# A change to a kernel

A Trainium2 kernel in raw Bass. Each change is traced through the code before it is run; then its result is given, and at the end why.

## The inputs

From the reference program:

~~~python
kernel_name = 'mk_decoder_postln_d1_seqx_r4_a7d312'
~~~

The reference program's inputs, by name, type and shape:

~~~text
x: float32 [16, 128, 256]
ctx_1024: float32 [16, 128, 256]
L0_attn_A: float32 [64, 64]
L0_attn_Bw: float32 [64, 256]
L0_attn_Bb: float32 [64]
L0_attn_Cw: float32 [256, 64]
L0_attn_Cb: float32 [256]
L0_attn_Dw: float32 [256, 256]
L0_attn_Db: float32 [256]
L0_attn_W_ih: float32 [384, 256]
L0_attn_b_ih: float32 [384]
L0_attn_W_hh: float32 [384, 128]
L0_attn_b_hh: float32 [384]
L0_attn_proj_w: float32 [256, 128]
L0_attn_proj_b: float32 [256]
L0_attn_gate_w: float32 [2, 256]
L0_attn_gate_b: float32 [2]
L0_xattn_Wq: float32 [256, 256]
L0_xattn_Wk: float32 [256, 256]
L0_xattn_Wv: float32 [256, 256]
L0_ffn_gate_w: float32 [256, 8]
L0_ffn_gate_b: float32 [8]
L0_ffn_w1: float32 [8, 256, 1024]
L0_ffn_b1: float32 [8, 1024]
L0_ffn_w2: float32 [8, 1024, 256]
L0_ffn_b2: float32 [8, 256]
~~~

## The kernel

This version passes the check below. Parts that the changes do not touch are left out, as marked.

~~~python
from contextlib import ExitStack
import concourse.bass as bass
from concourse import mybir
F32 = mybir.dt.float32
U32 = mybir.dt.uint32
F16 = mybir.dt.float16
BF16 = mybir.dt.bfloat16
ALU = mybir.AluOpType
ACT = mybir.ActivationFunctionType
AX = mybir.AxisListType
B, N, D = 16, 128, 256
SSM, RNN = 64, 128
FF, E = 1024, 8
S = B * N
CAP = int(1.25 * S / E)
CT = -(-CAP // 128)
P = 128
ST = P // B
TILES = S // P
CH = 2 * ST
CHUNKS = N // CH
HD = D // P
# ... lines 23 to 26 left out
W_TOP = 2.0 ** 7
TINY = 1e-24
PAIRS = ((0, 0), (1, 0), (0, 1))
V_FIRST = (1, 3, 9, 11)
V_EARLY = len(V_FIRST)
V_SLOTS = (2, 4, 6, 7, 9, 11)
PIECES = ("k0", "k1", "k2", "k3", "k4", "k5", "v0", "v1", "k6", "v2", "k7", "v3", "v4", "v5", "v6", "v7")
HI_STEP = (1, 1, 2, 2, 3, 3, 4, 5, 5, 6, 8, 8, 9, 10, 12, 13)
LO_STEP = (2, 3, 4, 5, 6, 6, 7, 7, 8, 8, 9, 9, 10, 13, 13, 14)
RET_DOWN = 2.0 ** -8
PE_WARM = 6
CC = {}
_at = 0
for _name, _w in (("ident", P), ("cosq", N), ("sinq", N), ("cosk", N), ("sink", N), ("mask", N),
# ... lines 41 to 45 left out
def mk_decoder_kernel(nc, xtok, xT, ctxT, consts, AbE, BwT, CwE, DwT, W_ihT, b_rows, bsel, iota, W_hhT, projT,
                      gateT, gate_b, WqT, WkT, WvT, rgwT, rgb, w1, b1, w2, b2, out):
    x2_d = nc.dram_tensor("x2_d", (S, D), F32, kind="Internal").ap()
    ybuf = nc.dram_tensor("ybuf", (2 * S, D), F32, kind="Internal").ap()
    with ExitStack() as ctx:
        def sb(name, shape, dt=F32):
            return ctx.enter_context(nc.sbuf_tensor(name, shape, dt))
# ... lines 53 to 69 left out
        pw = sb("pw", [RNN, D])
        bz = sb("bz", [3 * 32, RNN + D])
        bzp = sb("bzp", [3 * 32, RNN + D], BF16)
        bzq = sb("bzq", [3 * 32, RNN + D], BF16)
        bst = sb("bst", [3 * 32, 512], F16)
        iota16 = sb("iota16", [P, P + E * CT], F16)
        ones16 = sb("ones16", [3 * 32, P], F16)
        gw = sb("gw", [P, HD, 2])
        gb = sb("gb", [P, 2])
        wq = sb("wq", [P, HD, D])
# ... lines 80 to 90 left out
        xfin_t = [sb(f"xfin_t{j}", [P, HD, P]) for j in range(2)]
        xres = [sb(f"xres{j}", [P, D]) for j in range(2)]
        hist = [sb(f"hist{j}", [RNN, ST * 2 * B]) for j in range(2)]
# ... lines 94 to 121 left out
        cq = sb("cq", [P, 2 * N])
        gxs = sb("gxs", [P, 2])
        s1a = sb("s1a", [P, D])
        s1b = sb("s1b", [P, D])
        st1 = sb("st1", [P, 6])
# ... lines 127 to 132 stand in the diff
        tm = sb("tm", [P, 4, 2 * P])
        wsq = tm[:, 0:HD, :]
        qr = sb("qr", [P, HD, 2 * P])
        qp = [sb(f"qp{i}", [P, HD, 2 * P], F16) for i in range(2)]
        ret = sb("ret", [P, B, CH])
        rp = [sb(f"rp{i}", [P, B, CH], F16) for i in range(2)]
# ... lines 139 to 141 left out
        mv2 = sb("mv2", [P, 2, 2])
        ve2 = sb("ve2", [P, 2])
        rs2 = sb("rs2", [P, 2])
        x2 = sb("x2", [P, TILES, D])
# ... lines 146 to 200 left out
        zero = sb("zero", [P, D])
# ... lines 202 to 207 left out
        bank = [ctx.enter_context(nc.psum_tensor(f"bank{i}", [P, 512], F32)) for i in range(8)]
        RZ = bank[0:2]
        NS = bank[2:4]
        FB = bank[4]
        QB = bank[5]
        TB = bank[6]
        SC = bank[7]
        NW = 2 * ST * B
        names = ("w_hh w_k w_v w_rec w_fin w_att w_late w_in w_sel pz_ready c_load ctx_load0 ctx_load1 ctx_load2 ctx_load3 xin0 xin1 xfin0 xfin1 xres0 xres1 "
# ... lines 217 to 225 stand in the diff
        def ev(ap):
            return ap.rearrange("p (c two) -> p c two", two=2)[:, :, 0]
        def od(ap):
            return ap.rearrange("p (c two) -> p c two", two=2)[:, :, 1]
        def k_products(i):
            return ktm if i % 2 == 0 else x2[:].rearrange("p k d -> p (k d)")[:, 0:2048].rearrange("p (a b) -> p a b", a=4)
# ... lines 232 to 241 left out
        def halves(bk):
            return bk[:, 0:2 * (P + E)].rearrange("p (h c) -> p h c", h=2)[:, :, 0:P]
# ... lines 244 to 249 left out
        def _(sp):
# ... lines 251 to 318 left out
            for r in range(3):
                sp.wait_ge(q[f"ost{r}"], 16 * len(range(r, CHUNKS, 3)))
        @block.gpsimd
        def _(pool):
            def rot_k(i):
                pool.wait_ge(q["k_mul"], 4 * (i + 1))
                t = k_products(i)
                pool.tensor_tensor(kT[:, 0, bass.ts(i, 512)], t[:, 0, :], t[:, 1, :], ALU.subtract).then_inc(q["k_rot"], 1)
                pool.tensor_tensor(kT[:, 1, bass.ts(i, 512)], t[:, 2, :], t[:, 3, :], ALU.add).then_inc(q["k_rot"], 1)
            def rstd(var, eps, out_, ready, done, scratch, n):
                pool.wait_ge(var, n)
                pool.tensor_tensor(scratch[0], scratch[1], epst[:, 0:scratch[0].shape[-1]], ALU.add).then_inc(eps, 1)
                pool.wait_ge(eps, n)
# ... lines 332 to 368 stand in the diff
            pool.wait_ge(q["init_v"], INIT_V)
# ... lines 370 to 385 stand in the diff
                w = slice(j * TILES, (j + 1) * TILES)
                pool.wait_ge(q["hi1_ready"], j + 1)
                pool.tensor_tensor(hit[:, w, :], hi1[:, w, :], con("tok").unsqueeze(2).to_broadcast([P, TILES, E * CT]),
# ... lines 389 to 393 left out
            pool.wait_ge(q["x2_st"], 16 * CHUNKS)
# ... lines 395 to 443 left out
        def _(act):
            def rec(g, j, s):
                t = CH * g + ST * j + s
                act.wait_ge(q["rz_ready"], t + 1)
                nc.scalar.activation(od(rzb[:]), RZ[j][:, s * 2 * B:(s + 1) * 2 * B], ACT.Sigmoid).then_inc(q["r_ready"], 1)
# ... lines 449 to 471 stand in the diff
            def w_square(i):
                if i == 0:
# ... lines 474 to 479 left out
                nc.scalar.activation(wsq, (wq, wk, wv)[i][:], ACT.Square, accum_out=sq[:, i:i + 1]).then_inc(q["wsqs"], 1)
            def v_out(b):
                act.wait_ge(q["v_mm"], b + 1)
                nc.scalar.copy(vt[:, b, :], v_bank(b)[:, 0:D]).then_inc(q["v_copy"], 1)
# ... lines 484 to 490 left out
            def high(piece):
                i = int(piece[1:])
                if piece[0] == "k":
                    act.wait_ge(q["k_rot"], i + 1)
                    dst, src, k = kp[0][:, i % 2, bass.ts(i // 2, 512)], kT[:, i % 2, bass.ts(i // 2, 512)], 1
                else:
# ... lines 497 to 517 stand in the diff
                        if 2 <= s < 10:
                            c_square(2 * s - 4)
# ... lines 520 to 526 stand in the diff
                        if s == 1:
                            act.wait_ge(q["scl_done"], 1)
                        for n, piece in enumerate(PIECES):
                            if HI_STEP[n] == s:
                                high(piece)
            act.dma_start(wih[:], W_ihT.rearrange("(h p) r -> p h r", p=P)).then_inc(q["w_in"], 16)
            act.dma_start(whh[:], W_hhT).then_inc(q["w_hh"], 16)
            act.dma_start(bst[:], bsel).then_inc(q["w_sel"], 16)
# ... lines 535 to 547 stand in the diff
                        act.wait_ge(q[f"w{p // 2 + 1}l{j}"], 16 * i + 16)
                    src = quarter(w1t[j], w2t[j], p)
                    if p > 1 or not (isinstance(e, int) and e == 0):
# ... lines 551 to 556 left out
            def w_high(e, j, p):
                if p == 0:
                    act.wait_ge(q["wscl_ready"], 4 * e + 1)
                nc.scalar.activation(quarter(w1p[j][0], w2p[j][0], p), quarter(w1t[j], w2t[j], p), ACT.Copy,
                                     scale=wscl[j][:, p // 2:p // 2 + 1]).then_inc(q["w_hi"], 1)
            def exponentials(part, a, b):
# ... lines 563 to 569 stand in the diff
            squares(0, 0, 0)
            exponentials(1, TILES - 4, TILES)
            squares(1, 1, 0)
            def rows_high(e, j):
                act.wait_ge(q["xtr_ready"], e + 1)
                for h in range(HD):
                    nc.scalar.copy(xp[j][0][:, h, :], bank[h][:, 0:CAP]).then_inc(q["xhi_ready"], 1)
            def hidden(e, j, f):
# ... lines 578 to 582 left out
                nc.scalar.activation(h32[:, f % 4, :], bank[2 + f % 4][:, 0:CAP], ACT.Relu,
                                     bias=b1s[j][:, f:f + 1]).then_inc(q["h32_ready"], 1)
            def expert(i, j):
# ... lines 586 to 599 left out
                for h in range(HD):
                    nc.scalar.activation(yT[:, h, :], bank[6 + h][:, 0:CAP], ACT.Identity, scale=wund[j][:],
                                         bias=b2t[:, bass.ds(e * HD + h, 1)]).then_inc(q["yT_ready"], 1)
# ... lines 603 to 610 left out
            def weighted(c):
                act.wait_ge(q[f"yl{c}"], 32)
                nc.scalar.activation(yg[c][:, 0, :], yg[c][:, 0, :], ACT.Copy, scale=wt[:, 0, 2 * c:2 * c + 1]).then_inc(q["c_w"], 1)
            weighted(0)
            weighted(1)
            for c in range(CHUNKS):
# ... lines 617 to 621 left out
                for i in range(2):
                    last = nc.scalar.activation(ot[c % 3][:, i, :], cb[(2 * c + i) % 4], ACT.Identity,
                                                bias=nm3[:, c, i:i + 1], scale=rs3[:, c, i:i + 1])
                last.then_inc(q["o_ready"], 1)
        @block.tensor
        def _(pe):
            def mm(out_, lhsT, rhs, start=True, stop=True):
# ... lines 629 to 634 stand in the diff
                mm(RZ[j][:, 0:NW], bzq[:, 0:RNN], bst[:, 0:NW], start, False)
                return mm(NS[j][:, 0:NW], bzq[:, 0:RNN], bst[:, NW:2 * NW], start, False)
            def in_half(j, h):
                for i in range(3):
                    if i < 2:
                        o = RZ[j][:, 0:NW].rearrange("p (s i b) -> p i s b", i=2, b=B)[:, i]
# ... lines 641 to 644 left out
            def in_b(j):
                in_half(j, 1).then_inc(q["in_done"], 1)
            def rec(g, j, s, first=False):
# ... lines 648 to 656 left out
                if first:
# ... lines 658 to 661 left out
                    mm(NS[j][:, NW:NW + 16], ones16[:], no[:, 0:16], False, False).then_inc(q["ns_ready"], 1)
# ... lines 663 to 669 left out
                pe.wait_ge(q["h2_done"], t + 1)
# ... lines 671 to 673 left out
            def fin_a(n, j):
                pe.wait_ge(q[f"xfin{j}"], 16 * ((n - j) // 2 + 1) if isinstance(n, int) else 8 * n + (16 - 8 * j))
                if not isinstance(n, int) or n >= 1:
# ... lines 677 to 689 stand in the diff
                    for h in range(HD):
                        last = mm(TB[:, h * 256 + j * P:h * 256 + (j + 1) * P], x1[j][:, h * P:(h + 1) * P], con("perm"))
                last.then_inc(q["x1tr_ready"], 1)
            def q_proj(c, o):
                if o == 0:
# ... lines 695 to 702 stand in the diff
                    pe.wait_ge(q["x2_ready"], 2 * c + 1)
                if part == 0:
                    pe.wait_ge(q["ql_ready"], 2 * c + 2)
                for b in range(part * B // 2, (part + 1) * B // 2):
                    for i, (x, y, h) in enumerate((x, y, h) for x, y in PAIRS for h in range(HD)):
                        last = mm(bk[:].rearrange("p (c x) -> p c x", c=2)[:, :, b * CH:(b + 1) * CH], kp[x][:, h, b * N:(b + 1) * N],
                                  twice(of_batch(qp[y][:, h, :], b)), i == 0, i == 5)
                if part == 1:
                    last.then_inc(q["sc_ready"], 1)
            def mix(c, part, drain=False):
                bk = (NS[1], RZ[1]) if drain else (QB, SC)
                if part == 0:
                    pe.wait_ge(q["rl_ready"], c + 1)
                for b in range(part * B // 2, (part + 1) * B // 2):
                    for h in range(HD):
                        for i, (x, y) in enumerate(PAIRS):
                            last = mm(bk[h][:].rearrange("p (c j b t) -> p c j b t", c=2, j=2, b=B)[:, :, :, b, :],
                                      vp[x][:, b, h * P:(h + 1) * P], twice(rp[y][:, b, :]), i == 0, i == 2)
                if part == 1:
                    last.then_inc(q["pv_ready"], 1)
            def back(c):
                pe.wait_ge(q["res_ready"], 2 * c + 2)
                for j, bk in enumerate((QB, SC)):
                    for h in range(HD):
                        last = mm(bk[:, h * P:h * P + P + E], sT[:, h, j * P:(j + 1) * P], rgi[:, h, :], h == 0, h == 1)
                last.then_inc(q["back_ready"], 1)
# ... lines 729 to 736 left out
            def v_mm(b):
# ... lines 738 to 741 left out
                elif b > 0:
                    pe.wait_ge(q["v_copy"], b if b < V_EARLY else b - 1)
                for h in range(HD):
                    last = mm(v_bank(b)[:, 0:D], ctxb[:, h, b * N:(b + 1) * N], wv[:, h, :], h == 0, h == 1)
                last.then_inc(q["v_mm"], 1)
            def sums():
# ... lines 748 to 761 stand in the diff
                        pe.wait_ge(q["wsplit"], 2)
# ... lines 763 to 802 stand in the diff
                            pe.wait_ge(q["w_k"], 16)
# ... lines 804 to 807 left out
                        if s in V_FIRST:
# ... lines 809 to 815 stand in the diff
                        if s == 15:
                            pe.wait_ge(q["kv_lo"], 16)
            no = zero[:].bitcast(F16)[0:3 * 32, :]
# ... lines 819 to 826 left out
            in_b(0)
            pe.wait_ge(q["bsplit"], 4)
            pe.wait_ge(q["w_sel"], 32)
# ... lines 830 to 849 stand in the diff
            q_proj(c, 1)
            mix(c - 1, 1)
            scores(c, 0, True)
            scores(c, 1, True)
            back(c - 1)
            mix(c, 0, True)
            mix(c, 1, True)
            pe.wait_ge(q["x2_ready"], 2 * c + 1)
            back(c)
            pe.wait_ge(q["rt"], RT_CUM)
# ... lines 860 to 862 left out
            last.then_inc(q["rmm"], 1)
# ... lines 864 to 946 left out
        def _(dve):
            def rec(g, j, s):
# ... lines 949 to 952 left out
                nc.vector.tensor_tensor_scan(ub[:], rzb[:, 0:2 * B], NS[j][:, s * 32:s * 32 + 32], 0.0,
                                             ALU.mult, ALU.add).then_inc(q["npre_ready"], 1)
                nc.vector.tensor_scalar(ev(mb[:]), od(rzb[:, 2 * B:4 * B]), hneg[:, 0:1], hup[:, 0:1], ALU.mult, ALU.add)
                nc.vector.tensor_tensor(od(mb[:]), od(rzb[:, 2 * B:4 * B]), h_of(pj, ps), ALU.mult).then_inc(q["zh_ready"], 1)
# ... lines 957 to 961 left out
                nc.vector.tensor_tensor_scan(h1[:], nb[:], mb[:], 0.0, ALU.mult, ALU.add).then_inc(q["h1_done"], 1)
                nc.vector.tensor_tensor_scan(hist[j][:, s * 32:(s + 1) * 32], nb[:], mb[:], 0.0, ALU.mult, ALU.add).then_inc(q["hist_done"], 1)
                dve.wait_ge(q["hist_done"], t + 1)
                nc.vector.tensor_tensor(h2[:], h_of(j, s), od(h1[:]), ALU.subtract).then_inc(q["h2_done"], 1)
# ... lines 966 to 971 stand in the diff
                    dve.wait_ge(q["fuse_a"], n + 1)
                    nc.vector.scalar_tensor_tensor(s1b[:], FB[:, D:2 * D], gxs[:, 1:2], s1a[:], ALU.mult, ALU.add).then_inc(q["fuse_b"], 1)
            def stats_1(n):
                dve.wait_ge(q["fuse_b"], n + 1)
                nc.vector.bn_stats(st1[:], s1b[:]).then_inc(q["stat1"], 1)
                dve.wait_ge(q["init_v"], INIT_V)
                dve.wait_ge(q["stat1"], n + 1)
                nc.vector.bn_aggr(mv1[:], st1[:]).then_inc(q["var1"], 1)
# ... lines 980 to 992 stand in the diff
                    nc.vector.tensor_tensor(qp[1][:, h, :], qr[:, h, :], qp[0][:, h, :], ALU.subtract).then_inc(q["ql_ready"], 1)
            def ret_low(c):
                dve.wait_ge(q["rh_ready"], c + 1)
                nc.vector.tensor_tensor(rp[1][:], ret[:], rp[0][:], ALU.subtract).then_inc(q["rl_ready"], 1)
            def decay(c, bk=SC):
                dve.wait_ge(q["sc_ready"], c + 1)
                m = con("mask")[:, bass.ts(c, CH)].unsqueeze(1).to_broadcast([P, B, CH])
                nc.vector.tensor_tensor(ret[:], bk[:, 0:B * CH].rearrange("p (b t) -> p b t", t=CH), m,
                                        ALU.mult).then_inc(q["ret_ready"], 1)
            def residual(c, h, bk=(QB, SC)):
                if h == 0:
                    dve.wait_ge(q["x1R_ready"], c + 1)
                    dve.wait_ge(q["pv_ready"], c + 1)
                nc.vector.scalar_tensor_tensor(sT[:, h, :], bk[h][:, 0:256], und[:, 2:3], x1R[:, h, :],
                                               ALU.mult, ALU.add).then_inc(q["res_ready"], 1)
            def stats_2(c):
                dve.wait_ge(q["back_ready"], c + 1)
                for i, bk in enumerate((QB, SC)):
                    for h in range(HD):
                        last = nc.vector.bn_stats(st2[:, i, h, :], halves(bk)[:, h, :])
                last.then_inc(q["stat2"], 1)
            def var_2(c):
                dve.wait_ge(q["init_v"], INIT_V)
                dve.wait_ge(q["stat2"], c + 1)
                for i in range(2):
                    last = nc.vector.bn_aggr(mv2[:, i, :], st2[:, i, :, :])
                last.then_inc(q["var2"], 1)
            def logits(c, j):
                if j == 0:
                    dve.wait_ge(q["rstd2"], c + 1)
                bk = (QB, SC)[j]
                nc.vector.scalar_tensor_tensor(lg[:, bass.ds(2 * c + j, 1), :].rearrange("p o e -> p (o e)"), bk[:, P:P + E], rs2[:, j:j + 1],
                                               rgbt[:], ALU.mult, ALU.add).then_inc(q["lg_ready"], 1)
            def norm_2(c, j):
                bk = (QB, SC)[j]
                nc.vector.tensor_scalar(x2[:, bass.ds(2 * c + j, 1), :].rearrange("p o (h d) -> p (o h) d", h=HD), halves(bk), mv2[:, j, 0:1],
                                        rs2[:, j:j + 1], ALU.subtract, ALU.mult).then_inc(q["x2_ready"], 1)
# ... lines 1030 to 1050 left out
                nc.vector.tensor_scalar(nrm[:], nrm[:], TINY, None, ALU.max).then_inc(q["nrm_done"], 1)
# ... lines 1052 to 1055 left out
            def tables():
                dve.wait_ge(q["scl_done"], 1)
                nc.vector.tensor_scalar(cq[:], cst[:, CC["cosq"][0]:CC["sinq"][1]], scl[:, 0:1], None, ALU.mult).then_inc(q["scl_done"], 1)
# ... lines 1059 to 1063 left out
            def low(n):
                i = int(PIECES[n][1:])
                dve.wait_ge(q["kv_hi"], n + 1)
                if PIECES[n][0] == "k":
                    w = bass.ts(i // 2, 512)
                    dst, src, first, k = kp[1][:, i % 2, w], kT[:, i % 2, w], kp[0][:, i % 2, w], 1
                else:
# ... lines 1071 to 1077 stand in the diff
                        if s == 0:
# ... lines 1079 to 1110 stand in the diff
                        if s == 10:
                            dve.wait_ge(q["w_fin"], 16 * 5)
# ... lines 1113 to 1119 stand in the diff
                            scales()
                        if s == 10:
                            tables()
                        for n in range(len(PIECES)):
                            if LO_STEP[n] == s:
                                low(n)
            nc.vector.memset(ones16[:], 1.0).then_inc(q["pz_ready"], 1)
            nc.vector.memset(zero[:], 0.0).then_inc(q["pz_ready"], 1)
            nc.vector.memset(rzb[:], 0.0).then_inc(q["init_v"], 1)
            nc.vector.memset(nb[:], 0.0).then_inc(q["init_v"], 1)
            nc.vector.memset(hist[1][:], 0.0).then_inc(q["init_v"], 1)
# ... lines 1131 to 1138 left out
            nc.vector.tensor_tensor(bzr, bz[:], bzp[:], ALU.subtract).then_inc(q["bsplit"], 1)
# ... lines 1140 to 1144 left out
            nc.vector.tensor_tensor(bzq[64:96, :], bzr[64:96, :], bzq[64:96, :], ALU.subtract).then_inc(q["bsplit"], 1)
# ... lines 1146 to 1155 left out
            nc.vector.scalar_tensor_tensor(whp[1][:], whh[:], hdown[:, 0:1], whp[0][:], ALU.mult, ALU.subtract).then_inc(q["wsplit"], 1)
            dve.wait_ge(q["init_p"], INIT_P)
            nc.vector.memset(h1[:], 0.0).then_inc(q["h1_done"], 1)
# ... lines 1159 to 1168 stand in the diff
            fuse(n, 1, 0)
            fuse(n, 1, 1)
            decay(c - 1)
            stats_1(n)
            norm_1(n, 1)
            step = [0]
            def then(ins):
                step[0] += 1
                ins.then_inc(q["rt"], 1)
                dve.wait_ge(q["rt"], step[0])
            def soften(a, b, part):
                def bk(ap):
                    return ap.unsqueeze(2).to_broadcast([P, b - a, E])
                t = slice(a, b)
                dve.wait_ge(q["lg_ready"], b)
# ... lines 1184 to 1186 left out
                dve.wait_ge(q["ract"], part + 1)
# ... lines 1188 to 1360 left out
def _constants():
# ... lines 1362 to 1372 left out
    scale = base[None, :].astype(np.float64) ** (pos[:, None] / 512.0)
# ... lines 1374 to 1446 left out
~~~

## The check

Each version is built for the chip and then run in the instruction-level simulator with its race detector on. The run must end, and the outputs must be finite and agree with the reference within bounds. A version can fail by a data race, a semaphore race, a deadlock, NaN or inf, wrong values, a read of memory that it has not written, or a refusal by the build. The simulator fills memory that was never written with NaN and refuses most reads of bytes that still belong to an earlier tile.

## Change 1, to the kernel above

~~~diff
--- before.py
+++ after.py
@@ -127,6 +127,10 @@
         mv1 = sb("mv1", [P, 2])
         ve1 = sb("ve1", [P, 1])
         rs1 = sb("rs1", [P, 1])
+        ng1 = sb("ng1", [P, 1])
+        nm1 = sb("nm1", [P, 1])
+        ng2 = sb("ng2", [P, 2])
+        nm2 = sb("nm2", [P, 2])
         x1 = [sb(f"x1_{j}", [P, D]) for j in range(2)]
         x1T = sb("x1T", [P, HD, 2 * P])
         x1R = sb("x1R", [P, HD, 2 * P])
@@ -217,9 +221,9 @@
                  "init_v init_p hscale wsplit pw_ready bsplit k_mm k_mul k_rot v_mm v_copy wsqs csqs nsum cguard nrm_done inv_done scl_done gcent "
                  "kv_hi kv_lo "
                  "in_done rz_ready ns_ready r_ready sg_ready npre_ready n_ready zh_ready h1_done hist_done h2_done hs_done "
-                 "fin_ready gx_ready fuse_a fuse_b stat1 var1 eps1 rstd1 x1_ready x1tr_ready x1T_ready x1R_ready "
+                 "gate_ready fin_ready gx_ready fuse_a fuse_b stat1 var1 eps1 neg1 pow1 rstd1 shift1 x1_ready x1tr_ready x1T_ready x1R_ready "
                  "q_ready qmul_ready qr_ready qh_ready ql_ready sc_ready ret_ready rh_ready rl_ready pv_ready res_ready back_ready "
-                 "stat2 var2 eps2 rstd2 lg_ready x2_ready rt ract rmm "
+                 "stat2 var2 eps2 neg2 rstd2 shift2 lg_ready x2_ready rt ract rmm "
                  "zrow x2_st hi_ready hi1_ready hit_ready ws_ready ix_ready imm imm_read gix_ready xe0 xe1 w1l0 w1l1 w2l0 w2l1 xtr_ready xhi_ready xlo_ready h_mm h32_ready h_hi h_lo y_mm wsq_ready wnsum wnrm_ready winv_ready wscl_ready w_hi w_lo yT_ready ytr_ready yt_ready yst0 yst1 "
                  "yl0 yl1 yl2 yl3 yl4 yl5 yl6 yl7 c_w c_even c_odd c_b stat3 var3 eps3 neg3 pow3 rstd3 o_ready ost0 ost1 ost2")
         q = {n: sem(n) for n in names.split()}
@@ -332,37 +336,52 @@
                 pool.tensor_tensor(out_, scratch[0], mhalf[:, 0:scratch[0].shape[-1]], ALU.pow).then_inc(done, 1)
             def rstd_1(n):
                 rstd(q["var1"], q["eps1"], rs1[:], None, q["rstd1"], (ve1[:], mv1[:, 1:2]), n + 1)
-            def rot_q(c):
-                for h, op in enumerate((ALU.subtract, ALU.add)):
-                    pool.wait_ge(q["qmul_ready"], 2 * c + h + 1)
-                    pool.tensor_tensor(qr[:, h, :], tm[:, 2 * h, :], tm[:, 2 * h + 1, :], op).then_inc(q["qr_ready"], 1)
-            def q_low(c):
-                for h in range(HD):
-                    pool.wait_ge(q["qh_ready"], 2 * c + h + 1)
-                    pool.tensor_tensor(qp[1][:, h, :], qr[:, h, :], qp[0][:, h, :], ALU.subtract).then_inc(q["ql_ready"], 1)
-            def ret_low(c):
-                pool.wait_ge(q["rh_ready"], c + 1)
-                pool.tensor_tensor(rp[1][:], ret[:], rp[0][:], ALU.subtract).then_inc(q["rl_ready"], 1)
+            def rot_q(c, h):
+                pool.wait_ge(q["qmul_ready"], 2 * c + 2)
+                op = (ALU.subtract, ALU.add)[h]
+                pool.tensor_tensor(qr[:, h, :], tm[:, 2 * h, :], tm[:, 2 * h + 1, :], op).then_inc(q["qr_ready"], 1)
+            def q_low(c, h):
+                pool.wait_ge(q["qh_ready"], 2 * c + h + 1)
+                pool.tensor_tensor(qp[1][:, h, :], qr[:, h, :], qp[0][:, h, :], ALU.subtract).then_inc(q["ql_ready"], 1)
             def rstd_2(c):
                 rstd(q["var2"], q["eps2"], rs2[:], None, q["rstd2"], (ve2[:], mv2[:, :, 1]), c + 1)
-            def iteration(g, A, M):
-                if A:
-                    rstd_1(2 * g - 2)
-                    if not M:
-                        rot_k(3)
-                    rstd_1(2 * g - 1)
-                if A and not M:
-                    for i in range(8):
-                        pool.dma_start(ybuf[i * 4 * P:(i + 1) * 4 * P, :].rearrange("(k p) d -> p k d", p=P),
-                                       zero[:].unsqueeze(1).to_broadcast([P, 4, D])).then_inc(q["zrow"], 16)
-                if M:
-                    ret_low(g - 2)
-                if A:
-                    rot_q(g - 1)
-                if M:
-                    rstd_2(g - 2)
-                if A:
-                    q_low(g - 1)
+            def shift_1(g):
+                pool.tensor_tensor(ng1[:], zero[:, 0:1], mv1[:, 0:1], ALU.subtract).then_inc(q["neg1"], 1)
+                pool.wait_ge(q["neg1"], g - 1)
+                pool.wait_ge(q["rstd1"], 2 * g - 1)
+                pool.tensor_tensor(nm1[:], ng1[:], rs1[:], ALU.mult).then_inc(q["shift1"], 1)
+            def shift_2(c):
+                pool.tensor_tensor(ng2[:], zero[:, 0:2], mv2[:, :, 0], ALU.subtract).then_inc(q["neg2"], 1)
+                pool.wait_ge(q["neg2"], c + 1)
+                pool.wait_ge(q["rstd2"], c + 1)
+                pool.tensor_tensor(nm2[:], ng2[:], rs2[:], ALU.mult).then_inc(q["shift2"], 1)
+            def behind(g, s):
+                pool.wait_ge(q["h2_done"], CH * g + s + 2)
+            def iteration(g):
+                rstd_1(2 * g - 2)
+                shift_1(g)
+                rstd_1(2 * g - 1)
+                behind(g, 11)
+                rot_q(g - 1, 0)
+                behind(g, 12)
+                rot_q(g - 1, 1)
+                behind(g, 13)
+                q_low(g - 1, 0)
+                rstd_2(g - 2)
+                shift_2(g - 2)
+                behind(g, 14)
+                q_low(g - 1, 1)
+            def second():
+                rstd_1(0)
+                rot_k(3)
+                rstd_1(1)
+                for i in range(8):
+                    pool.dma_start(ybuf[i * 4 * P:(i + 1) * 4 * P, :].rearrange("(k p) d -> p k d", p=P),
+                                   zero[:].unsqueeze(1).to_broadcast([P, 4, D])).then_inc(q["zrow"], 16)
+                for h in range(HD):
+                    rot_q(0, h)
+                for h in range(HD):
+                    q_low(0, h)
             pool.memset(ones[:], 1.0).then_inc(q["init_p"], 1)
             pool.memset(mhalf[:], -0.5).then_inc(q["init_p"], 1)
             pool.memset(epst[:], EPS).then_inc(q["init_p"], 1)
@@ -370,16 +389,15 @@
             pool.wait_ge(q["init_p"], INIT_P)
             for i in range(3):
                 rot_k(i)
-            iteration(0, False, False)
             pool.wait_ge(q["nrm_done"], 1)
             pool.tensor_tensor(inv[:], nrm[:], mhalf[:], ALU.pow).then_inc(q["inv_done"], 1)
-            iteration(1, True, False)
+            second()
             with pool.Fori(2, CHUNKS) as g:
-                iteration(g, True, True)
+                iteration(g)
             rstd_1(TILES - 2)
             rstd_1(TILES - 1)
-            ret_low(CHUNKS - 2)
-            rot_q(CHUNKS - 1)
+            for h in range(HD):
+                rot_q(CHUNKS - 1, h)
             rstd_2(CHUNKS - 2)
             rstd_2(CHUNKS - 1)
             for j in range(2):
@@ -449,23 +467,30 @@
                 nc.scalar.activation(sgb[:], RZ[j][0:SSM, NW + s * B:NW + (s + 1) * B], ACT.Sigmoid).then_inc(q["sg_ready"], 1)
                 act.wait_ge(q["npre_ready"], t + 1)
                 nc.scalar.activation(od(nb[:]), od(ub[:]), ACT.Tanh).then_inc(q["n_ready"], 1)
-            def gates(n):
-                act.wait_ge(q["fin_ready"], n + 1)
+            def gates(n, j):
+                act.wait_ge(q["gate_ready"], n + 1)
                 for i in range(2):
-                    nc.scalar.activation(gxs[:, i:i + 1], TB[:, i:i + 1], ACT.Sigmoid, bias=gb[:, i:i + 1]).then_inc(q["gx_ready"], 1)
-            def x1T_copy(c):
+                    nc.scalar.activation(gxs[:, i:i + 1], RZ[j][:, 3 * P + i:3 * P + i + 1], ACT.Sigmoid, bias=gb[:, i:i + 1]).then_inc(q["gx_ready"], 1)
+            def x1T_copy(c, h):
                 act.wait_ge(q["x1tr_ready"], c + 1)
-                for h in range(HD):
-                    nc.scalar.copy(x1T[:, h, :], TB[:, h * 256:(h + 1) * 256]).then_inc(q["x1T_ready"], 1)
+                nc.scalar.copy(x1T[:, h, :], TB[:, h * 256:(h + 1) * 256]).then_inc(q["x1T_ready"], 1)
             def x1R_copy(c, first=False):
                 act.wait_ge(q["x1T_ready"], 2 * c + 2)
                 if not first:
                     act.wait_ge(q["res_ready"], 2 * c)
                 nc.scalar.copy(x1R[:], x1T[:]).then_inc(q["x1R_ready"], 1)
-            def q_high(c):
-                for h in range(HD):
-                    act.wait_ge(q["qr_ready"], 2 * c + h + 1)
-                    nc.scalar.copy(qp[0][:, h, :], qr[:, h, :]).then_inc(q["qh_ready"], 1)
+            def q_high(c, h):
+                act.wait_ge(q["qr_ready"], 2 * c + h + 1)
+                nc.scalar.copy(qp[0][:, h, :], qr[:, h, :]).then_inc(q["qh_ready"], 1)
+            def norm_1(g):
+                act.wait_ge(q["shift1"], g - 1)
+                nc.scalar.activation(x1[0][:], s1b[:], ACT.Identity, bias=nm1[:], scale=rs1[:]).then_inc(q["x1_ready"], 1)
+            def norm_2(c, j):
+                if j == 0:
+                    act.wait_ge(q["shift2"], c + 1)
+                    act.wait_ge(q["lg_ready"], 2 * c + 2)
+                nc.scalar.activation(x2[:, bass.ds(2 * c + j, 1), :].rearrange("p o (h d) -> p (o h) d", h=HD), halves((QB, SC)[j]), ACT.Identity,
+                                     bias=nm2[:, j:j + 1], scale=rs2[:, j:j + 1]).then_inc(q["x2_ready"], 1)
             def ret_high(c):
                 act.wait_ge(q["ret_ready"], c + 1)
                 nc.scalar.copy(rp[0][:], ret[:]).then_inc(q["rh_ready"], 1)
@@ -497,21 +522,43 @@
                     act.wait_ge(q["v_copy"], 2 * i + 2)
                     dst, src, k = vp[0][:, 2 * i:2 * i + 2, :], vt[:, 2 * i:2 * i + 2, :], 2
                 nc.scalar.activation(dst, src, ACT.Copy, scale=scl[:, k:k + 1]).then_inc(q["kv_hi"], 1)
-            def iteration(g, A, M):
+            def iteration(g):
+                for s in range(CH):
+                    rec(g, s // ST, s % ST)
+                    if s == 1:
+                        gates(2 * g - 1, 1)
+                    if s == 2:
+                        norm_1(g)
+                    if s == 6:
+                        ret_high(g - 2)
+                        x1T_copy(g - 1, 0)
+                    if s == 7:
+                        x1T_copy(g - 1, 1)
+                    if s == 12:
+                        x1R_copy(g - 1)
+                    if s == 13:
+                        q_high(g - 1, 0)
+                        gates(2 * g, 0)
+                    if s == 14:
+                        q_high(g - 1, 1)
+                    if s == 15:
+                        norm_2(g - 2, 0)
+                        norm_2(g - 2, 1)
+            def early(g, A):
                 for s in range(CH):
                     rec(g, s // ST, s % ST)
                     if A and s == 1:
-                        gates(2 * g - 1)
-                    if M and s == 6:
-                        ret_high(g - 2)
+                        gates(2 * g - 1, 1)
                     if A and s == 7:
-                        x1T_copy(g - 1)
+                        x1T_copy(g - 1, 0)
+                        x1T_copy(g - 1, 1)
                     if A and s == 11:
-                        x1R_copy(g - 1, not M)
+                        x1R_copy(g - 1, True)
                     if s == 13:
-                        gates(2 * g)
+                        gates(2 * g, 0)
                     if A and s == 14:
-                        q_high(g - 1)
+                        q_high(g - 1, 0)
+                        q_high(g - 1, 1)
                     if not A:
                         if s in V_FIRST:
                             v_out(V_FIRST.index(s))
@@ -520,7 +567,7 @@
                             c_square(2 * s - 3)
                         if 10 <= s < 13:
                             w_square(s - 10)
-                    elif not M:
+                    else:
                         if s in V_SLOTS:
                             for b in range(2):
                                 v_out(V_EARLY + 2 * V_SLOTS.index(s) + b)
@@ -535,13 +582,14 @@
             act.wait_ge(q["init_v"], INIT_V)
             act.wait_ge(q["init_p"], INIT_P)
             nc.scalar.activation(warm[:], epst[:, 0:1], ACT.Sigmoid)
-            iteration(0, False, False)
-            iteration(1, True, False)
+            early(0, False)
+            early(1, True)
             with act.Fori(2, CHUNKS) as g:
-                iteration(g, True, True)
-            gates(TILES - 1)
+                iteration(g)
+            gates(TILES - 1, 1)
             ret_high(CHUNKS - 2)
-            x1T_copy(CHUNKS - 1)
+            x1T_copy(CHUNKS - 1, 0)
+            x1T_copy(CHUNKS - 1, 1)
             def squares(e, j, i):
                 for p in range(4):
                     if p % 2 == 0:
@@ -563,7 +611,8 @@
                 act.wait_ge(q["rt"], RT_EXP[part])
                 nc.scalar.activation(pe_[:, a:b, :], pe_[:, a:b, :], ACT.Exp).then_inc(q["ract"], 1)
             exponentials(0, 0, TILES - 4)
-            q_high(CHUNKS - 1)
+            q_high(CHUNKS - 1, 0)
+            q_high(CHUNKS - 1, 1)
             x1R_copy(CHUNKS - 1)
             ret_high(CHUNKS - 1)
             act.wait_ge(q["w_late"], 80)
@@ -629,6 +678,8 @@
                 return nc.tensor.matmul(out_, lhsT, rhs, start=start, stop=stop, skip_group_check=True)
             def in_a(n, j):
                 pe.wait_ge(q[f"xin{j}"], 16 * ((n - j) // 2 + 1) if isinstance(n, int) else 8 * n + (16 - 8 * j))
+                if not isinstance(n, int) or n >= 2:
+                    pe.wait_ge(q["gx_ready"], 2 * n - 2)
                 in_bias(j)
                 in_half(j, 0)
             def in_bias(j, start=True):
@@ -677,13 +728,13 @@
                     pe.wait_ge(q["fuse_b"], n)
                 mm(FB[:, 0:D], hsb[j][:], cwe[:], True, False)
                 mm(FB[:, 0:D], xfin_t[j][:, 0, :], dw[:, 0, :], False, False)
-                mm(FB[:, D:2 * D], ones16[:], bzq[:, RNN:RNN + D], False, False)
+                for h in range(HD):
+                    last = mm(RZ[j][:, 3 * P:3 * P + 2], xfin_t[j][:, h, :], gw[:, h, :], h == 0, h == 1)
+                last.then_inc(q["gate_ready"], 1)
             def fin_b(n, j):
                 mm(FB[:, 0:D], xfin_t[j][:, 1, :], dw[:, 1, :], False, True)
-                mm(FB[:, D:2 * D], od(hist[j][:]), pw[:], False, True)
-                for h in range(HD):
-                    last = mm(TB[:, 0:2], xfin_t[j][:, h, :], gw[:, h, :], h == 0, h == 1)
-                last.then_inc(q["fin_ready"], 1)
+                mm(FB[:, D:2 * D], ones16[:], bzq[:, RNN:RNN + D], False, False)
+                mm(FB[:, D:2 * D], od(hist[j][:]), pw[:], False, True).then_inc(q["fin_ready"], 1)
             def x1_tr(c):
                 pe.wait_ge(q["x1_ready"], 2 * c + 2)
                 for j in range(2):
@@ -695,8 +746,7 @@
                     pe.wait_ge(q["x1T_ready"], 2 * c + 2)
                 for h in range(HD):
                     last = mm(TB[:, o * 256:(o + 1) * 256], wq[:, h, o * P:(o + 1) * P], x1T[:, h, :], h == 0, h == 1)
-                if o == 1:
-                    last.then_inc(q["q_ready"], 1)
+                last.then_inc(q["q_ready"], 1)
             def scores(c, part, drain=False):
                 bk = NS[0] if drain else SC
                 if part == 0 and not drain:
@@ -748,14 +798,43 @@
                 pe.wait_ge(q["wsqs"], 3)
                 pe.wait_ge(q["csqs"], HD * B)
                 pe.wait_ge(q["w_late"], 80)
-                pe.wait_ge(q["gx_ready"], 2)
+                pe.wait_ge(q["v_copy"], V_EARLY)
                 mm(TB[:, 64:67], ones[:], sq[:, 0:3])
                 for h in range(HD):
                     mm(TB[:, 96:96 + B], ones[:], sq[:, 3 + h * B:3 + (h + 1) * B], h == 0, h == 1)
                 for h in range(HD):
                     last = mm(TB[:, 72:72 + E], ones[:], rgw[:, h, :], h == 0, h == 1)
                 last.then_inc(q["nsum"], 1)
-            def iteration(g, A, M, has_next):
+            def iteration(g, has_next):
+                for s in range(CH):
+                    rec(g, s // ST, s % ST)
+                    if s == 0:
+                        fin_a(2 * g - 1, 1)
+                    if s == 1:
+                        fin_b(2 * g - 1, 1)
+                    if s in (2, 3):
+                        scores(g - 2, s - 2)
+                    if s == 4:
+                        in_a(2 * g + 1, 1)
+                    if s == 5:
+                        x1_tr(g - 1)
+                    if s == 6:
+                        in_b(1)
+                    if s in (7, 10):
+                        mix(g - 2, (s - 7) // 3)
+                    if s in (8, 9):
+                        q_proj(g - 1, s - 8)
+                    if s == 11:
+                        fin_a(2 * g, 0)
+                    if s == 12:
+                        back(g - 2)
+                    if s == 13:
+                        fin_b(2 * g, 0)
+                    if has_next and s == 14:
+                        in_a(2 * g + 2, 0)
+                    if has_next and s == 15:
+                        in_b(0)
+            def early(g, A):
                 for s in range(CH):
                     rec(g, s // ST, s % ST, not A and s == 0)
                     if not A and s == 0:
@@ -763,40 +842,27 @@
                     if A and s == 0:
                         fin_a(2 * g - 1, 1)
                     if A and s == 1:
-                        pe.wait_ge(q["gx_ready"], 4 * g - 2)
-                        if not M:
-                            pe.wait_ge(q["gcent"], 1)
-                            pe.wait_ge(q["nrm_done"], 1)
+                        pe.wait_ge(q["gcent"], 1)
+                        pe.wait_ge(q["nrm_done"], 1)
                         fin_b(2 * g - 1, 1)
-                    if M and s in (2, 4):
-                        scores(g - 2, (s - 2) // 2)
                     if s == 3:
                         in_a(2 * g + 1, 1)
                     if s == 5:
                         in_b(1)
                     if A and s == 6:
-                        pe.wait_ge(q["gx_ready"], 4 * g)
                         x1_tr(g - 1)
-                    if M and s in (7, 9):
-                        mix(g - 2, (s - 7) // 2)
                     if A and s in (8, 10):
                         q_proj(g - 1, (s - 8) // 2)
-                    if M and s == 11:
-                        back(g - 2)
                     if s == 12:
                         if not A:
                             pe.wait_ge(q["w_fin"], 16 * 5)
                             pe.wait_ge(q["pw_ready"], 1)
                         fin_a(2 * g, 0)
                     if s == 13:
-                        if A:
-                            pe.wait_ge(q["qmul_ready"], 2 * g)
-                        else:
-                            pe.wait_ge(q["v_copy"], V_EARLY)
                         fin_b(2 * g, 0)
-                    if has_next and s == 14:
+                    if s == 14:
                         in_a(2 * g + 2, 0)
-                    if has_next and s == 15:
+                    if s == 15:
                         in_b(0)
                     if not A:
                         if s == 0:
@@ -809,7 +875,7 @@
                             v_mm(V_FIRST.index(s))
                         if s == 15:
                             sums()
-                    elif not M:
+                    else:
                         if s in V_SLOTS:
                             for b in range(2):
                                 v_mm(V_EARLY + 2 * V_SLOTS.index(s) + b)
@@ -830,20 +896,19 @@
             pe.wait_ge(q["init_v"], INIT_V)
             pe.wait_ge(q["init_p"], INIT_P)
             in_bias(0, False)
-            iteration(0, False, False, True)
-            iteration(1, True, False, True)
+            early(0, False)
+            early(1, True)
             with pe.Fori(2, CHUNKS - 1) as g:
-                iteration(g, True, True, True)
-            iteration(CHUNKS - 1, True, True, False)
+                iteration(g, True)
+            iteration(CHUNKS - 1, False)
             c = CHUNKS - 1
             pe.wait_ge(q["hs_done"], N + 1)
             pe.wait_ge(q["h2_done"], N + 1)
             fin_a(TILES - 1, 1)
-            pe.wait_ge(q["gx_ready"], 2 * TILES - 2)
             fin_b(TILES - 1, 1)
             scores(c - 1, 0)
             scores(c - 1, 1)
-            pe.wait_ge(q["gx_ready"], 2 * TILES)
+            pe.wait_ge(q["qmul_ready"], 2 * c)
             x1_tr(c)
             mix(c - 1, 0)
             q_proj(c, 0)
@@ -966,6 +1031,9 @@
             def fuse(n, j, part):
                 if part == 0:
                     dve.wait_ge(q["gx_ready"], 2 * n + 2)
+                    dve.wait_ge(q["fin_ready"], n + 1)
+                    if not isinstance(n, int):
+                        dve.wait_ge(q["x1_ready"], n)
                     dve.wait_ge(q[f"xres{j}"], 16 * ((n - j) // 2 + 1) if isinstance(n, int) else 8 * n + (16 - 8 * j))
                     nc.vector.scalar_tensor_tensor(s1a[:], FB[:, 0:D], gxs[:, 0:1], xres[j][:], ALU.mult, ALU.add).then_inc(q["fuse_a"], 1)
                 else:
@@ -980,13 +1048,17 @@
             def norm_1(n, j):
                 dve.wait_ge(q["rstd1"], n + 1)
                 nc.vector.tensor_scalar(x1[j][:], s1b[:], mv1[:, 0:1], rs1[:], ALU.subtract, ALU.mult).then_inc(q["x1_ready"], 1)
-            def rotate(c, h):
-                dve.wait_ge(q["q_ready"], c + 1)
-                for i, (half, w) in enumerate(((0, 0), (1, 1)) if h == 0 else ((1, 0), (0, 1))):
-                    tab = cq[:, bass.ds(c * CH + w * N, CH)].rearrange("p (j t) -> p j t", j=2).unsqueeze(2).to_broadcast([P, 2, B, ST])
-                    last = nc.vector.tensor_tensor(tm[:, 2 * h + i, :].rearrange("p (j b t) -> p j b t", j=2, b=B),
-                                                   TB[:, half * 256:(half + 1) * 256].rearrange("p (j b t) -> p j b t", j=2, b=B), tab, ALU.mult)
-                last.then_inc(q["qmul_ready"], 1)
+            def turn(c, o, i):
+                dve.wait_ge(q["q_ready"], 2 * c + o + 1)
+                n, w = ((0, 0), (2, 1), (3, 0), (1, 1))[2 * o + i]
+                tab = cq[:, bass.ds(c * CH + w * N, CH)].rearrange("p (j t) -> p j t", j=2).unsqueeze(2).to_broadcast([P, 2, B, ST])
+                last = nc.vector.tensor_tensor(tm[:, n, :].rearrange("p (j b t) -> p j b t", j=2, b=B),
+                                               TB[:, o * 256:(o + 1) * 256].rearrange("p (j b t) -> p j b t", j=2, b=B), tab, ALU.mult)
+                if i == 1:
+                    last.then_inc(q["qmul_ready"], 1)
+            def rotate(c, o):
+                for i in range(2):
+                    turn(c, o, i)
             def q_low(c):
                 for h in range(HD):
                     dve.wait_ge(q["qh_ready"], 2 * c + h + 1)
@@ -1071,7 +1143,41 @@
                     w = slice(2 * i, 2 * i + 2)
                     dst, src, first, k = vp[1][:, w, :], vt[:, w, :], vp[0][:, w, :], 2
                 nc.vector.scalar_tensor_tensor(dst, src, scl[:, k:k + 1], first, ALU.mult, ALU.subtract).then_inc(q["kv_lo"], 1)
-            def iteration(g, A, M):
+            def iteration(g):
+                for s in range(CH):
+                    rec(g, s // ST, s % ST)
+                    if s == 0:
+                        stats_1(2 * g - 2)
+                    if s in (1, 2):
+                        fuse(2 * g - 1, 1, s - 1)
+                    if s == 3:
+                        stats_1(2 * g - 1)
+                    if s == 4:
+                        norm_1(2 * g - 1, 1)
+                    if s == 5:
+                        decay(g - 2)
+                    if s == 6:
+                        ret_low(g - 2)
+                    if s == 8:
+                        turn(g - 1, 0, 0)
+                    if s == 9:
+                        turn(g - 1, 0, 1)
+                        turn(g - 1, 1, 0)
+                    if s == 10:
+                        turn(g - 1, 1, 1)
+                        residual(g - 2, 0)
+                    if s == 11:
+                        residual(g - 2, 1)
+                    if s == 12:
+                        stats_2(g - 2)
+                    if s == 13:
+                        var_2(g - 2)
+                    if s in (13, 14):
+                        fuse(2 * g, 0, s - 13)
+                    if s == 15:
+                        logits(g - 2, 0)
+                        logits(g - 2, 1)
+            def early(g, A):
                 for s in range(CH):
                     rec(g, s // ST, s % ST)
                     if A:
@@ -1079,32 +1185,16 @@
                             stats_1(2 * g - 2)
                         if s == 1:
                             norm_1(2 * g - 2, 0)
-                        if s == 2:
-                            fuse(2 * g - 1, 1, 0)
-                        if s == 3:
-                            fuse(2 * g - 1, 1, 1)
-                    if A:
+                        if s in (2, 3):
+                            fuse(2 * g - 1, 1, s - 2)
                         if s == 4:
                             stats_1(2 * g - 1)
                         if s == 5:
                             norm_1(2 * g - 1, 1)
-                    if M:
-                        if s == 5:
-                            decay(g - 2)
-                        if s == 10:
-                            residual(g - 2, 0)
-                            residual(g - 2, 1)
-                    if A and s in (11, 12):
-                        rotate(g - 1, s - 11)
-                    if M:
-                        if s == 13:
-                            stats_2(g - 2)
-                            var_2(g - 2)
+                        if s in (11, 12):
+                            rotate(g - 1, s - 11)
                     if s in (14, 15):
                         fuse(2 * g, 0, s - 14)
-                        if M:
-                            logits(g - 2, s - 14)
-                            norm_2(g - 2, s - 14)
                     if not A:
                         if s >= 1:
                             k_rotate(s - 1)
@@ -1113,7 +1203,7 @@
                             nc.vector.tensor_scalar(pw[:], pw[:], hdown[:, 0:1], None, ALU.mult).then_inc(q["pw_ready"], 1)
                         if s == 15:
                             norms()
-                    elif not M:
+                    else:
                         if s == 0:
                             k_rotate(15)
                         if s == 1:
@@ -1159,10 +1249,10 @@
             nc.vector.memset(h2[:], 0.0).then_inc(q["h2_done"], 1)
             nc.vector.memset(mb[:], 0.0).then_inc(q["hs_done"], 1)
             nc.vector.memset(st2[:], 0.0).then_inc(q["x2_ready"], 1)
-            iteration(0, False, False)
-            iteration(1, True, False)
+            early(0, False)
+            early(1, True)
             with dve.Fori(2, CHUNKS) as g:
-                iteration(g, True, True)
+                iteration(g)
             n, c = TILES - 1, CHUNKS - 1
             stats_1(n - 1)
             norm_1(n - 1, 0)
~~~

### Trace

1. Hunks in order.
- SBUF gains ng1, nm1, ng2, nm2. Semaphores gain gate_ready, neg1, pow1, shift1, neg2, shift2.
- Pool: rot_q and q_low are split per half. ret_low leaves Pool. shift_1, shift_2 and behind appear, with iteration(g) and second().
- ACT: gates reads RZ[j] columns 384 and 385 after gate_ready. x1T_copy and q_high are split. norm_1 (x1[0]) and norm_2 (x2) are new here. The loop body is separate from early().
- PE: in_a waits on gx_ready. Gate matmuls move from TB into RZ[j] inside fin_a. q_ready now counts per half. Slots are rearranged.
- DVE: fuse part 0 waits on fin_ready and, for a loop-valued n, on x1_ready. turn replaces rotate's body. The loop drops norm_1 for even n and norm_2, and takes ret_low.

2. Gate columns. NW = 2*8*16 = 256. The SSM part read by ACT is `NW + s * B`, which ends at 384, so 3*P = 384..385 lies outside it and inside the 512-column bank. The gate matmul at h == 0 carries start=True, which by the Trainium skill's PSUM page clears the written bits of the whole bank in the written quadrants. Does that break an open group? fin_a(2g-1, 1) runs at s = 0 after rec(g, 0), when the RZ[1] steps of g-1 are over, and in_a(2g+1, 1) restarts that bank at s = 4. For j = 0 the same holds: steps s < 8 are past, fin_a is at 11 or 12, in_a at 14. The bits are not needed in between.

3. in_a reuse of RZ[j]. `pe.wait_ge(q["gx_ready"], 2 * n - 2)`: for n = 2 it asks for 2, given by gates(0, 0) at ACT s = 13 against PE s = 14. For n = 3 it asks for 4, given by gates(1, 1) at ACT s = 1 of the second pass, against PE s = 3. Both can be met, and both order the gate read before the rewrite.

4. early(1). gates(1, 1) waits for gate_ready 2, from fin_a(1, 1) at s = 0. fuse(1, 1, 0) is at DVE s = 2 with n a Python int, so only gx_ready >= 4, fin_ready >= 2 and xres1 are waited on. fin_b(1, 1) at PE s = 1 gives the second fin_ready. x1_ready is raised by DVE norm_1(0, 0) at s = 1 and norm_1(1, 1) at s = 5, so it ends this pass at 2. fuse(2, 0, ·) at s = 14, 15 again has an int n. No block here. q_proj(0, 1) at PE s = 10 precedes rotate at DVE s = 11.

5. Pool order in the loop. rstd_1(2g-2) needs var1 from stats_1(2g-2) at DVE s = 0. shift_1(2) waits for neg1 >= 1 and rstd1 >= 3, both produced just before on Pool, and raises shift1 to 1. ACT's norm_1(2) asks for shift1 >= 1. Those values agree.

6. First loop trip, g = 2. Does DVE ever pass its new wait? The lines are `if s in (1, 2): fuse(2 * g - 1, 1, s - 1)` and, in part 0, `if not isinstance(n, int): dve.wait_ge(q["x1_ready"], n)`. Here n = 3 and comes from the Fori register, so DVE stops after rec(2, 1) until x1_ready >= 3. The count stands at 2 from step 4. DVE's own next increment is norm_1(3, 1) at s = 4, later on its queue. The third must be ACT's norm_1(2).

7. Where is ACT's norm_1? `rec(g, s // ST, s % ST)` comes first in each slot, then `if s == 2: norm_1(g)`. So ACT must finish rec for s = 2, t = 34, first. Inside it: `act.wait_ge(q["npre_ready"], t + 1)`, that is 35. npre_ready is raised by DVE's tensor_tensor_scan into ub in DVE rec, once per step. DVE has done steps 0 to 33, so the count is 34. The 35th comes from DVE rec(2, 0, 2), which follows fuse(3, 1, 0) in DVE's stream.

8. Could an offset open the cycle? A starting increment on npre_ready would let tanh read ub before its scan. One on x1_ready would let x1_tr(0), waiting for 2, start with x1[1] unwritten. The printed seeds are h1_done, h2_done, hs_done and x2_ready. Some initial lines are left out, but none of the printed ones raises either. The cycle stands: DVE at s = 1 waits for ACT's norm_1, ACT at s = 2 waits for DVE's rec of s = 2. PE and Pool raise neither semaphore. The wait guards s1b, which only part 1 at s = 2 writes, yet even there it would come after DVE rec(2), so its placement in part 0 is what blocks.

9. Other loop hazards. rs1, mv1 and nm1 rewritten for 2g-1 come after stats_1(2g-1), itself behind the x1_ready wait, so ACT's reads are covered. In the loop turn(c, 0, 0) at DVE s = 8 reads TB after q_ready 2c+1, while PE's q_proj(c, 1) at s = 9 writes the same bank. PE rec at s = 9 waits for h2_done of step 8, raised before the turn. This may be a bank conflict, with q_proj's other waits left out. It lies at s = 8 or 9 of g = 2, beyond the stop. x1_tr at PE s = 5 is beyond it too.

10. Weighing. The early passes show no printed fault. On every schedule the first trip of the loop stops at s = 1 on DVE and s = 2 on ACT. The TB overlap is only possible, and is met later. The forecast is a deadlock.

Verdict before the run: it deadlocks (chance of passing: 4 in 100).

### Result

The version deadlocked.

~~~text
DeadlockException: Deadlock detected!
simulate(): machine quiescent with 43 timeline(s) still parked — deadlock:
  core 0 I-1015: parked on SemWait { wait: SyncWait { sync_type: semaphore, id: 147, ant_name: Some("npre_ready"), wait_mode: sem_ge_reg, wait_value: None, wait_reg: Some("Activation_tmp_1009") }, receive_overhead_ns: 8 }
  core 0 I-101: parked on SemWait { wait: SyncWait { sync_type: semaphore, id: 158, ant_name: Some("fuse_b"), wait_mode: sem_ge_imm, wait_value: Some(4), wait_reg: None }, receive_overhead_ns: 0 }
  core 0 I-2270: parked on SemWait { wait: SyncWait { sync_type: semaphore, id: 153, ant_name: Some("hs_done"), wait_mode: sem_ge_reg, wait_value: None, wait_reg: Some("PE_tmp_2267") }, receive_overhead_ns: 29 }
~~~

## Trying a fix

Steps 6 to 8 found this: I-1015 is Activation's npre_ready wait; fuse_b 4 is the blocked fuse(3). Only part 1 writes s1b, so the x1_ready wait belongs there. Also mended: the tail lost ret_low(CHUNKS - 2), and step 9's TB overlap needs both q_ready halves.

~~~diff
--- before.py
+++ after.py
@@ -1033,9 +1033,9 @@
                     dve.wait_ge(q["gx_ready"], 2 * n + 2)
                     dve.wait_ge(q["fin_ready"], n + 1)
-                    if not isinstance(n, int):
-                        dve.wait_ge(q["x1_ready"], n)
                     dve.wait_ge(q[f"xres{j}"], 16 * ((n - j) // 2 + 1) if isinstance(n, int) else 8 * n + (16 - 8 * j))
                     nc.vector.scalar_tensor_tensor(s1a[:], FB[:, 0:D], gxs[:, 0:1], xres[j][:], ALU.mult, ALU.add).then_inc(q["fuse_a"], 1)
                 else:
+                    if not isinstance(n, int):
+                        dve.wait_ge(q["x1_ready"], n)
                     dve.wait_ge(q["fuse_a"], n + 1)
                     nc.vector.scalar_tensor_tensor(s1b[:], FB[:, D:2 * D], gxs[:, 1:2], s1a[:], ALU.mult, ALU.add).then_inc(q["fuse_b"], 1)
@@ -1050,5 +1050,5 @@
                 nc.vector.tensor_scalar(x1[j][:], s1b[:], mv1[:, 0:1], rs1[:], ALU.subtract, ALU.mult).then_inc(q["x1_ready"], 1)
             def turn(c, o, i):
-                dve.wait_ge(q["q_ready"], 2 * c + o + 1)
+                dve.wait_ge(q["q_ready"], 2 * c + 2)
                 n, w = ((0, 0), (2, 1), (3, 0), (1, 1))[2 * o + i]
                 tab = cq[:, bass.ds(c * CH + w * N, CH)].rearrange("p (j t) -> p j t", j=2).unsqueeze(2).to_broadcast([P, 2, B, ST])
@@ -1262,4 +1262,5 @@
             stats_1(n)
             norm_1(n, 1)
+            ret_low(c - 1)
             step = [0]
             def then(ins):
~~~

At s = 2 DVE has run its rec before waiting, so ACT can finish rec and norm_1. mix(c - 1, 0) in the tail now gets its rl_ready count. The q_ready wait at s = 8 needs PE's rec of s = 9, whose h2_done is already raised. The risk is left-out code: an extra wait in PE rec, or a tail that likely calls no ret_low for chunk c - 1. A pass is more likely than not. Chance of passing: 77 in 100.

The patched version passed the check.

The pass confirms that the wait fits in part 1. It proves neither the `q_ready` hunk nor the tail's `ret_low(c - 1)` alone; the latter rests on a guess at left-out lines. In "fuse_b 4 is the blocked fuse(3)", the count 4 is the increment that the blocked fuse(3) would give: I-101 is a wait for it, not fuse(3) itself. Waiting for both `q_ready` halves gives up the overlap of `turn(c, 0, 0)` with PE's second projection, which writes the bank that the turn reads. The version was not run on a chip.

## Why change 1 failed

The rule comes from the code: queues run in order, so a wait must not stand before an instruction that its own signal needs. Before the change `norm_1` and `fuse` shared DVE's queue, and no such wait was needed. A chip would hang too, on every schedule.

The second rule is a count: chunk `CHUNKS - 2` still needs its rl_ready increment, which Pool's tail call gave before.

The trace in hindsight. Steps 6 and 7 decided it. The message agrees with them: it prints Activation's npre_ready wait, though its printed lines do not show DVE's x1_ready wait. Step 9 is false in "rs1, mv1 and nm1 rewritten for 2g-1": `shift_1(g)` writes nm1 once per trip, so for 2g-1 only mv1 and rs1 change. It is also false that `q_proj` has left-out waits: the diff prints the rest, and the second half has no wait of its own. Its doubt about TB was thus sound, but no run tested it alone; the patched version orders both halves before the reads.

Step 8 rightly marked unseen seeds, and the result settles them. The trace missed a likely later fault: Pool's `ret_low(CHUNKS - 2)` was removed, while DVE's loop ends at `ret_low(CHUNKS - 3)`. Without the added `ret_low(c - 1)`, rl_ready likely stays short for `mix(c - 1, 0)`.

To carry over. When a step moves to another engine and a new wait guards its input, place both in the slot order of each queue and check that nothing which the signal needs, directly or through another engine, stands behind the wait on the waiting engine's queue. When a block leaves one engine's loop, also count its drain calls.
